# A change to a kernel

A Trainium2 kernel in raw Bass. Each change is traced through the code before it is run; then its result is given, and at the end why.

## The inputs

The reference program's inputs, by name, type and shape:

~~~text
x: float32 [625, 768]
src: int32 [10000]
dst: int32 [10000]
edge_type_4: int32 [10000]
L0_gnn_W1: float32 [4, 768, 768]
L0_gnn_root1: float32 [768, 768]
L0_gnn_b1: float32 [768]
L0_gnn_W2: float32 [4, 768, 768]
L0_gnn_root2: float32 [768, 768]
L0_gnn_b2: float32 [768]
L0_gnn_W3: float32 [4, 768, 768]
L0_gnn_root3: float32 [768, 768]
L0_gnn_b3: float32 [768]
L1_gnn_W1: float32 [768, 768]
L1_gnn_b1: float32 [768]
L1_gnn_W2: float32 [768, 768]
L1_gnn_b2: float32 [768]
L2_gnn_W1: float32 [768, 1024]
L2_gnn_a_src1: float32 [4, 256]
L2_gnn_a_dst1: float32 [4, 256]
L2_gnn_b1: float32 [1024]
L2_gnn_g1: float32 [1024]
L2_gnn_be1: float32 [1024]
L2_gnn_Wr1: float32 [768, 1024]
L2_gnn_br1: float32 [1024]
L2_gnn_W2: float32 [1024, 768]
L2_gnn_a_src2: float32 [1, 768]
L2_gnn_a_dst2: float32 [1, 768]
L2_gnn_b2: float32 [768]
L2_gnn_g2: float32 [768]
L2_gnn_be2: float32 [768]
L2_gnn_Wr2: float32 [1024, 768]
L2_gnn_br2: float32 [768]
L3_gnn_W1: float32 [768, 768]
L3_gnn_a_src1: float32 [8, 96]
L3_gnn_a_dst1: float32 [8, 96]
L3_gnn_b1: float32 [768]
L3_gnn_W2: float32 [768, 768]
L3_gnn_a_src2: float32 [1, 768]
L3_gnn_a_dst2: float32 [1, 768]
L3_gnn_b2: float32 [768]
~~~

## The kernel

This version passes the check below. Parts that the changes do not touch are left out, as marked.

~~~python
from contextlib import ExitStack
import concourse.bass as bass
from concourse import mybir
F32 = mybir.dt.float32
F32R = mybir.dt.float32r
BF16 = mybir.dt.bfloat16
FP16 = mybir.dt.float16
I32 = mybir.dt.int32
I16 = mybir.dt.int16
ALU = mybir.AluOpType
ACT = mybir.ActivationFunctionType
AX = mybir.AxisListType
N = 625
D = 768
E = 10000
BP = 125
NB = N // BP
KC = D // 128
HW = 384
NREL = 4
RLAYERS = 3
ET = E // BP
PAIRS = 2
BUCKETS = PAIRS * NB
BLOCK_TILES = 88
GROUP = BLOCK_TILES // 2
# ... lines 27 to 32 left out
DIGITS = 7
GROUP_WORDS = -(-GROUP // DIGITS)
# ... lines 35 to 68 left out
        self.index = g.index + 1 if g else 0
# ... lines 70 to 142 left out
    for at in halves:
# ... lines 144 to 150 left out
class Memory:
    def __init__(self, nc):
        base = (nc.sbuf_base + 63) // 64 * 64
        def at(name, shape, dt, offset):
            return nc.alloc_sbuf_tensor_at(name, shape, dt, offset=base + offset)
# ... lines 156 to 164 left out
        al = ah + 50112
        ci = al + 50176
        h = ci + 6272
        bias = h + 6208
# ... lines 169 to 179 left out
        self.adj = [at(f"adjacency{r}", [128, NB, NC], F32R, al + (NREL - 1 - r) * 12544)
                    for r in range(NREL)]
# ... lines 182 to 184 left out
        self.bias0 = at("rgcn_bias", [128, RLAYERS, D], F32, bias)
        self.packed = at("packed_sums", [128, NB, NC], F32, ah + 25056)
        self.snapped = at("packed_snapped", [128, 2, NC], F32, ah + 37600)
        self.perm = at("slot_onehot", [128, 2, 128, BATCH], FP16, ah + 25056)
        self.goal = at("tile_onehot", [128, 2, 2, BLOCK_TILES, BATCH], FP16, ah + 29152)
        self.same = at("same_tile", [128, 2, BLOCK_TILES, BATCH], FP16, ah + 34784)
        self.iota_w = at("iota_wide", [128, 128, BATCH], FP16, ah + 37600)
# ... lines 192 to 194 left out
        self.oh_src = at("onehot_src", [128, BLOCK_TILES, BP + 1], BF16, al)
        self.oh_dst = at("onehot_dst", [128, OH_RING, NC], BF16, al + 22176)
        self.iota = at("iota", [128, N + 1], FP16, al + 34720)
        def edge(name, shape, dt, offset):
            return at(name, shape, dt, ci + offset)
        self.edges_i = edge("edges_int", [128, 3, ET], I32, 0)
        self.src_f = edge("src_f", [128, ET], F32, 960)
# ... lines 202 to 208 stand in the diff
        self.later = edge("bucket_after", [128, PAIRS * GROUP_WORDS * DIGITS], F32, 2656)
        self.word_f = edge("word_f", [128, 3 * GROUP_WORDS], F32, 3072)
        self.word_i = edge("tile_words", [128, 3 * GROUP_WORDS + 1], I32, 3168)
        self.tile_no = edge("tile_numbers", [128, PAIRS, GROUP_WORDS * DIGITS], F32, 3264)
        self.lower = edge("lower_buckets", [128, BUCKETS, BUCKETS], F32, 3680)
        self.sizes = edge("lower_sizes", [128, BUCKETS, BUCKETS], F32, 4096)
# ... lines 215 to 221 stand in the diff
        self.tile_f = edge("tile_f", [128, ET], F32, 7200)
        self.col_sums = edge("column_sums", [128, BUCKETS], BF16, 7520)
        self.key_h = edge("key_h", [128, ET], FP16, 8192)
        self.code_h = edge("code_h", [128, ET], FP16, 8352)
        self.slot_h = edge("slot_h", [128, ET], FP16, 8512)
        self.tile_h = edge("tile_h", [128, ET], FP16, 8672)
        self.local_f = edge("local_f", [128, ET], F32, 8832)
        self.s_odd = edge("sorted_odd", [128, BLOCK_TILES], F32, 9760)
        self.s_src = edge("sorted_src", [128, BLOCK_TILES], F32, 10112)
        self.s_val = edge("sorted_value", [128, BLOCK_TILES], F32, 10464)
        self.dst_pair = edge("dst_of_sweep", [128, 3, GROUP], F32, 11520)
        self.before = at("strictly_before", [128, BP], BF16, tail + 3072)
        self.init_rows = at("init_rows", [128, BP], BF16, tail + 3328)
        self.ones_b = at("ones_bf16", [128, 2], BF16, tail + 3584)
        self.degs = at("degrees", [128, NREL, NB], F32, tail)
        self.inv = at("inv_degrees", [128, NREL, NB], F32, tail + 96)
# ... lines 238 to 262 left out
        self.tiles = at("score_tiles", [128, 12, N], F32, ah + 56416)
# ... lines 264 to 275 left out
        self.al = at("al", [128, NB, 2 * HEADS3], F32, ah + 99008)
# ... lines 277 to 300 left out
        self.br1 = [at("br1_first", [128, HW], F32, h + 4096), at("br1_rest", [128, HID - HW], F32, bias + 6272)]
        self.max_scratch = at("max_scratch", [128, N], F32, bias + 6272)
def program(nc, x, src, dst, etype, weights, rgcn_bias, gcn_bias, vec, out):
    ctx = ExitStack()
    with ctx:
        nc.disable_value_cache = True
        mem = Memory(nc)
        ps = ctx.enter_context(nc.psum_tensor("psum", [128, 8 * 512], F32))
        def sem(name):
            return ctx.enter_context(nc.semaphore(name))
        consts_ready = sem("consts_ready")
        counts_cleared = sem("counts_cleared")
        edges_loaded = sem("edges_loaded")
# ... lines 314 to 319 stand in the diff
        ranked = sem("ranked")
        same_ready = sem("same_ready")
# ... lines 322 to 331 left out
        sweep_read = sem("sweep_read")
# ... lines 333 to 362 left out
        vchain = sem("vchain")
# ... lines 364 to 386 left out
        SWEEPS = 3
        READS = NB + 2
# ... lines 389 to 408 left out
        def turn_bank(q, banks):
            return banks[q % len(banks)]
# ... lines 411 to 416 stand in the diff
            for b in range(BATCHES):
                out += [("fill", b), ("perms", b)]
                if 0 <= b - 2 < NB:
                    out.append(("turn", b - 2))
                if 0 <= b - 4 < NB:
                    out.append(("lower", b - 4))
            out += [("weights", 0, RAW), ("sorted",)]
            for s in range(SWEEPS):
                for t in range(GROUP):
                    out.append(("tile", s, t))
                    if (s, t) in WEIGHTS_AFTER:
                        out.append(("weights",) + WEIGHTS_AFTER[s, t])
                    if t in ROOTS_AFTER[s]:
                        out.append(("root",) + roots.pop(0))
                    if s and t >= 14 and t % 5 == 4 and (t - 14) // 5 < NB:
                        out.append(("odd", s - 1, (t - 14) // 5))
                out.append(("sweep", s))
                if s < SWEEPS - 1:
                    out.append(("root",) + roots.pop(0))
# ... lines 436 to 511 left out
        def apart(q, h):
# ... lines 513 to 566 left out
        def _(sp):
            for i, v in enumerate((src, dst, etype)):
                sp.dma_start(mem.edges_i[0:BP, i, :], v.rearrange("(p t) -> p t", t=ET)).then_inc(edges_loaded, 16)
# ... lines 570 to 583 left out
            sp.wait_ge(over_read, 1 + 2 * NREL)
# ... lines 585 to 605 left out
        def _(pool):
            nc.gpsimd.iota(mem.iota[:, :], pattern=[[1, N + 1]], base=0, channel_multiplier=0,
                           allow_small_or_imprecise_dtypes=True)
            nc.gpsimd.memset(mem.ident[:, :], 0.0)
            nc.gpsimd.memset(mem.ones_b[:, :], 1.0)
            nc.gpsimd.memset(mem.before[:, :], 1.0).then_inc(consts_ready, 1)
            pool.wait_ge(consts_ready, 1)
            nc.gpsimd.affine_select(out=mem.ident[:, :], in_=mem.ident[:, :], compare_op=ALU.not_equal, fill=1.0,
# ... lines 614 to 619 stand in the diff
            nc.gpsimd.iota(mem.node[:, 0, :], pattern=[[BP, NB]], base=1, channel_multiplier=1,
                           allow_small_or_imprecise_dtypes=True)
            nc.gpsimd.iota(mem.node[:, 1, :], pattern=[[-BP, NB]], base=N, channel_multiplier=-1,
                           allow_small_or_imprecise_dtypes=True)
            nc.gpsimd.memset(mem.init_rows[0:2, :], -float(MIDDLE))
            nc.gpsimd.memset(mem.init_cols[0:2, :], 1.0).then_inc(consts_ready, 1)
            nc.gpsimd.iota(mem.tile_no[:, :, :], pattern=[[128 * GROUP, PAIRS], [128, GROUP_WORDS * DIGITS]], base=0,
                           channel_multiplier=0, allow_small_or_imprecise_dtypes=True)
            nc.gpsimd.memset(mem.lower[:, :, :], 128.0).then_inc(consts_ready, 1)
            pool.wait_ge(consts_ready, 4)
            nc.gpsimd.affine_select(out=mem.lower[:, :, :], in_=mem.lower[:, :, :], compare_op=ALU.is_gt, fill=0.0,
                                    base=0, pattern=[[1, BUCKETS], [-1, BUCKETS]], channel_multiplier=0
                                    ).then_inc(consts_ready, 1)
            pool.wait_ge(blocks_known, 1)
            nc.gpsimd.memset(mem.init_cols[0:1, :], float(BASE))
# ... lines 635 to 640 stand in the diff
                ins.then_inc(place_steps, 1)
                pool.wait_ge(place_steps, placed[0])
            def place_tiles():
                first, swap = mem.first, mem.swap[0:1, :]
                tiles, later = mem.tile_no[0:1, :, :].rearrange("p a b -> p (a b)"), mem.later[0:1, :]
                place = mem.place[0:1, :, :].rearrange("p a b -> p (a b)")
                words = [mem.word_f[0:1, i * GROUP_WORDS:(i + 1) * GROUP_WORDS] for i in range(3)]
                both = mem.word_f[0:1, 0:PAIRS * GROUP_WORDS]
                pool.wait_ge(sizes_ready, 1)
                nc.gpsimd.tensor_scalar(mem.word_i[0:1, 3 * GROUP_WORDS:], swap, float(GROUP * (BP + 1)), None, ALU.mult)
                place_step(nc.gpsimd.tensor_scalar(place, tiles, first[0:1, 1:2], None, ALU.is_ge))
                for b in range(2, BUCKETS):
                    place_step(nc.gpsimd.tensor_scalar(later, tiles, first[0:1, b:b + 1], float(1 - NB if b == NB else 1),
                                                       ALU.is_ge, ALU.mult))
                    place_step(nc.gpsimd.tensor_tensor(place, place, later, ALU.add))
                place_step(nc.gpsimd.tensor_copy(both, mem.place[0:1, :, DIGITS - 1]))
                for i in reversed(range(DIGITS - 1)):
                    place_step(nc.gpsimd.tensor_scalar(both, both, 8.0, None, ALU.mult))
                    place_step(nc.gpsimd.tensor_tensor(both, both, mem.place[0:1, :, i], ALU.add))
                place_step(nc.gpsimd.tensor_tensor(words[2], words[1], words[0], ALU.subtract))
                place_step(nc.gpsimd.tensor_scalar(words[2], words[2], swap, None, ALU.mult))
                place_step(nc.gpsimd.tensor_tensor(words[2], words[2], words[0], ALU.add))
# ... lines 663 to 778 left out
        def _(act):
# ... lines 780 to 789 left out
            def read_bank(m):
                nc.scalar.activation(mem.packed[0:BP, m, 0:512], bank(m), ACT.Copy).then_inc(sweep_read, 1)
            def read_tails(s):
                act.wait_ge(sweep_done, s + 1)
                act.wait_ge(decoded, s * PER_SWEEP)
                nc.scalar.activation(mem.packed[0:BP, 0:4, 512:NC],
                                     bank(5).rearrange("p (m n) -> p m n", m=4)[:, :, 0:TAIL], ACT.Copy
                                     ).then_inc(sweep_read, 1)
                nc.scalar.activation(mem.packed[0:BP, 4, 512:NC], bank(6, 0, TAIL), ACT.Copy).then_inc(sweep_read, 1)
            def read_odd(s, m):
                t = mem.snapped[0:BP, m % 2, :]
                act.wait_ge(sweep_read, s * READS + (m + 3 if s == SWEEPS - 1 else READS))
                nc.scalar.activation(t, mem.packed[0:BP, m, :], ACT.Copy, bias=SNAP, scale=1.0 / BASE
                                     ).then_inc(snapped, 1)
                act.wait_ge(snapped, s * NB + m + 1)
                if s < 2:
                    o = mem.cnt[0:BP, 2 * s + 1, m, :]
                else:
                    o = mem.odd[0:BP, m, :]
                nc.scalar.activation(o, t, ACT.Copy, bias=-SNAP).then_inc(odd_ready, 1)
# ... lines 810 to 813 left out
            def h_hi(i, m, u, scale=None):
                act.wait_ge(h_done, i + 1)
                p, slot = span(m), i % 2
                if scale is None:
                    nc.scalar.activation(mem.hh[0:p, slot, 0:HW], bank(ring_bank(u), 0, HW, p), ACT.Copy
                                         ).then_inc(h_hi_ready, 1)
                else:
                    nc.scalar.activation(mem.hh[0:p, slot, 0:HW], bank(ring_bank(u), 0, HW, p), ACT.Copy,
                                         scale=scale[0:p, m:m + 1]).then_inc(h_hi_ready, 1)
            def first_split(a, e):
                for c in range(a, e):
                    act.wait_ge(raw_loaded[c % RAW], 16 * (c // RAW + 1))
                    if c >= WRING:
# ... lines 827 to 832 stand in the diff
                if step[0] == "turn":
# ... lines 834 to 839 stand in the diff
                        first_split(*FIRST_SPLITS[step[1:]])
                    if last_sweep is not None:
                        for m in range(2, NB):
                            read_odd(last_sweep, m)
                        last_sweep = None
                elif step[0] == "sweep":
# ... lines 846 to 852 stand in the diff
                        read_odd(step[1], 1)
                        last_sweep = step[1]
            def counts_cast(r, m):
                act.wait_ge(decoded, (SWEEPS - 1) * PER_SWEEP + m + 1)
                p = span(m)
                nc.scalar.activation(mem.adj[r][0:p, m, :], mem.cnt[0:p, r, m, :], ACT.Identity,
                                     bias=mem.offset[0:p, r // 2:r // 2 + 1]).then_inc(adj_ready, 1)
# ... lines 860 to 870 stand in the diff
                if i == H_UNITS + 2:
                    act.wait_ge(gdeg_ready, 1)
                    nc.scalar.activation(mem.deg[0:BP, :], mem.deg[0:BP, :], ACT.Sqrt).then_inc(gsqrt_ready, 1)
            pre_order = list(PRE_SLOTS)
            def load_chunk(c):
# ... lines 876 to 878 left out
                if k == 0:
                    if n >= 2:
                        ends = [x for x, o in enumerate(PRE) if o[2] == LAYERS[o[0]].k - 1]
                        act.wait_ge(pre_used, ends[n - 2] + 1)
                    a, width = q.pieces[p]
                    for side in range(2):
                        act.dma_start(mem.pre_rows[:, n % 2, side, 0:width],
                                      vec[A_ROWS[i][side]][a:a + width].rearrange("(a n) -> a n", a=1)
                                      .to_broadcast([128, width])).then_inc(pre_rows_loaded[n % 2], 16)
# ... lines 888 to 892 left out
            act.wait_ge(over_read, 1 + 2 * NREL)
# ... lines 894 to 918 left out
            def norm(n, source, dest):
                def stage(m):
                    act.wait_ge(shift_ready[n], m + 1)
                    nc.scalar.activation(dest(m), source(m), ACT.Identity, bias=mem.shift[0:BP, m:m + 1],
                                         scale=mem.std[0:BP, m:m + 1]).then_inc(normed[n], 1)
# ... lines 924 to 949 left out
            def keep_row(h):
                act.wait_ge(row_sent, h + 1)
                a = row_col(Q0)
                nc.scalar.activation(kept_row(h), ps[0:BP, a:a + N], ACT.Copy, scale=1.0 - SLOPE).then_inc(row_kept, 1)
# ... lines 954 to 967 left out
            def source_exp(q, h, k):
                t = source_tile(q, h, k)
                act.wait_ge(tile_scored, scored(q, h, k))
                nc.scalar.activation(t, t, ACT.Exp, bias=mem.al_src2[0:BP, k, h:h + 1]).then_inc(tile_exp, 1)
# ... lines 972 to 982 left out
            def feature_product(q, loads={}):
                n = len(q.pieces)
                for g, bank_ in enumerate(q.banks[0:NB * n]):
# ... lines 986 to 1003 left out
                    if g == NB - 1:
                        act.wait_ge(al_turned, q.index + 1)
# ... lines 1006 to 1035 left out
            def out_scaled(q, u, dest):
                act.wait_ge(z_ready, (u if q.index == 0 else len(Q0.units) + u // 2) + 1)
# ... lines 1038 to 1044 left out
                nc.scalar.activation(dest, bank(q.out_bank(u), 0, width), ACT.Copy, scale=z).then_inc(part_read, 1)
# ... lines 1046 to 1128 left out
            def elu_exp(h):
# ... lines 1130 to 1136 left out
                if h < LAST:
                    nc.scalar.activation(strip(h), strip(h), ACT.Relu).then_inc(elu_pos, 1)
# ... lines 1139 to 1143 left out
            def head_read(h):
                act.wait_ge(z_ready, len(Q0.units) + NB + h + 1)
                for m in range(NB):
                    ins = nc.scalar.activation(strip(h)[:, m, :], head_out(h)[:, m, 0:C3], ACT.Copy,
                                               scale=mem.z[0:BP, m, h % 2:h % 2 + 1])
# ... lines 1149 to 1180 left out
        def _(dve):
            steps = [0]
            def link(ins):
                steps[0] += 1
                ins.then_inc(vchain, 1)
                dve.wait_ge(vchain, steps[0])
# ... lines 1187 to 1196 left out
                    ins.then_inc(xT_lo_ready, 1)
            dve.wait_ge(edges_loaded, 48)
            for i, t in enumerate((mem.src_f, mem.dst_f, mem.typ_f)):
# ... lines 1200 to 1224 stand in the diff
            link(nc.vector.tensor_scalar(mem.size_i[:, 0, :], bank(3, 0, BUCKETS, 128), 127.0, None, ALU.add))
            link(nc.vector.tensor_scalar(mem.size_i[:, 1, :], mem.size_i[:, 0, :], 7, None, ALU.logical_shift_right))
            link(nc.vector.tensor_copy(mem.size_f[:, :], mem.size_i[:, 1, :]))
            dve.wait_ge(consts_ready, 5)
            link(nc.vector.tensor_tensor(mem.sizes[:, :, :], mem.lower[:, :, :],
                                         mem.size_f[:, :].unsqueeze(1).to_broadcast([128, BUCKETS, BUCKETS]), ALU.mult))
            link(nc.vector.tensor_reduce(mem.first[:, :], mem.sizes[:, :, :], AX.X, ALU.add))
            nc.vector.tensor_scalar(mem.swap[:, :], mem.first[:, NB:NB + 1], 128.0 * (GROUP + 1), None, ALU.is_ge
                                    ).then_inc(sizes_ready, 1)
            for b in range(BUCKETS):
                ins = nc.vector.scalar_tensor_tensor(mem.ranks[0:BP, b, :], bank(1 + b // NB, b % NB * ET, (b % NB + 1) * ET),
                                                     mem.first[0:BP, b:b + 1], mem.inside[0:BP, b, :], ALU.add, ALU.mult)
            link(ins)
            link(nc.vector.tensor_reduce(mem.tile_f[0:BP, :], mem.ranks[0:BP, :, :].rearrange("p b t -> p t b"),
                                         AX.X, ALU.add))
            link(nc.vector.tensor_copy(mem.rank_i[0:BP, 0, :], mem.tile_f[0:BP, :]))
# ... lines 1241 to 1244 left out
            def over_width(t, b, width):
                return t[0:BP, b * BATCH:(b + 1) * BATCH].unsqueeze(1).to_broadcast([BP, width, BATCH])
            def fill(b):
# ... lines 1248 to 1250 left out
                same = mem.same[0:BP, r, :, :]
                nc.vector.tensor_tensor(same, mem.iota_w[0:BP, 0:BLOCK_TILES, :], over_width(mem.tile_h, b, BLOCK_TILES),
                                        ALU.is_equal).then_inc(same_ready, 1)
# ... lines 1254 to 1259 stand in the diff
                ins.then_inc(perm_ready, 1)
            def sorted_edges():
                dve.wait_ge(sorted_done, 1)
                p, q = bank(0, 0, BLOCK_TILES, 128), bank(0, BLOCK_TILES, 2 * BLOCK_TILES, 128)
                nc.vector.tensor_scalar(mem.s_odd[:, :], q, 256.0, None, ALU.is_ge)
                nc.vector.tensor_scalar(mem.s_src[:, :], q, -128.0, None, ALU.add)
                nc.vector.tensor_copy(mem.dst_pair[:, 0, :], p[:, 0:GROUP])
                nc.vector.tensor_scalar(mem.dst_pair[:, 1, :], p[:, GROUP:], -1024.0, None, ALU.add)
                link(nc.vector.tensor_scalar(mem.first_pair[:, :], p[:, 0:GROUP], -1024.0, None, ALU.add))
# ... lines 1269 to 1274 stand in the diff
                nc.vector.tensor_scalar(mem.offset[:, 0:1], mem.swap[:, :], -float(MIDDLE), float(MIDDLE), ALU.mult, ALU.add)
                nc.vector.tensor_scalar(mem.offset[:, 1:2], mem.swap[:, :], float(MIDDLE), None, ALU.mult)
                link(nc.vector.scalar_tensor_tensor(t, mem.dst_pair[:, 1, :], 1024.0, mem.first_pair[:, :], ALU.add, ALU.subtract))
                link(nc.vector.scalar_tensor_tensor(t, t, mem.swap[:, :], mem.first_pair[:, :], ALU.mult, ALU.add))
            def onehots(s, t):
# ... lines 1280 to 1286 stand in the diff
                                        None, ALU.is_equal).then_inc(onehot_ready, 1)
            def decode(s, m):
                dve.wait_ge(odd_ready, s * NB + m + 1)
                v = mem.packed[0:BP, m, :]
                if s < PAIRS:
                    nc.vector.scalar_tensor_tensor(mem.cnt[0:BP, 2 * s, m, :], mem.cnt[0:BP, 2 * s + 1, m, :], -float(BASE), v,
                                                   ALU.mult, ALU.add).then_inc(decoded, 1)
                else:
                    e, o = mem.even[0:BP, m % 2, :], mem.odd[0:BP, m, :]
                    link(nc.vector.scalar_tensor_tensor(e, o, -float(BASE), v, ALU.mult, ALU.add))
                    for t, at in ((e, added[0]), (o, added[0] + 1)):
                        c = mem.cnt[0:BP, bass.ds(at, 1), m, :].rearrange("p a n -> p (a n)")
                        ins = nc.vector.scalar_tensor_tensor(c, t, 2.0 * MIDDLE, c, ALU.add, ALU.add)
                    ins.then_inc(decoded, 1)
# ... lines 1301 to 1309 left out
            for step in plan:
                if step[0] == "fill":
                    fill(step[1])
                elif step[0] == "sorted":
# ... lines 1314 to 1316 left out
                elif step[0] == "weights":
                    weights_lo(*step[1:])
# ... lines 1319 to 1324 stand in the diff
                elif step[0] == "odd":
                    decode(*step[1:])
            def h_lo(i, m, u, scale=None):
# ... lines 1328 to 1330 left out
                if scale is None:
                    nc.vector.tensor_tensor(o, p, h, ALU.subtract).then_inc(h_lo_ready, 1)
                else:
                    nc.vector.scalar_tensor_tensor(o, p, scale[0:q, m:m + 1], h, ALU.mult, ALU.subtract
                                                   ).then_inc(h_lo_ready, 1)
            dve.wait_ge(decoded, PAIRS * PER_SWEEP)
            link(nc.vector.tensor_reduce(mem.row_sum[0:BP, :], mem.cnt[0:BP, :, :, N].rearrange("p r m -> p m r"),
                                         AX.X, ALU.add))
            for j in range(2):
                ins = nc.vector.scalar_tensor_tensor(mem.flag[0:BP, j, :], mem.row_sum[0:BP, :], float(EXACT - NREL * MIDDLE),
                                                     mem.node[0:BP, j, :], ALU.is_ge, ALU.mult)
            link(ins)
            nc.vector.tensor_reduce(mem.cand[0:BP, :], mem.flag[0:BP, :, :], AX.X, ALU.max).then_inc(cand_ready, 1)
            dve.wait_ge(sweep_done, SWEEPS)
# ... lines 1345 to 1528 left out
                ins.then_inc(wa_ready, 1)
            def beside(l, f, i):
                for c in PRE_SLOTS.get((l, f, i), []):
# ... lines 1532 to 1542 stand in the diff
                    if 4 <= i < 4 + (NREL - 1) * NB:
                        counts_lo(1 + (i - 4) // NB, (i - 4) % NB)
                    if i >= NB:
# ... lines 1546 to 1549 left out
                if l == 0 and f == 1:
# ... lines 1551 to 1554 left out
                    if i == 7:
                        dve.wait_ge(over_done, 2 * NREL + 1)
# ... lines 1557 to 1564 left out
                if l == 1 and f == 1 and i < 2 * NB:
                    if i == 0:
                        dve.wait_ge(res_loaded, 16)
                        dve.wait_ge(over_read, 2 * NREL + 1)
# ... lines 1569 to 1628 left out
            def masks(n):
                m, half = n // 2, n % 2
# ... lines 1631 to 1678 left out
            def scores_begin(q):
# ... lines 1680 to 1684 left out
                dve.wait_ge(al_ready, q.index + 1)
# ... lines 1686 to 1688 left out
                nc.vector.tensor_tensor(lo_, mem.al[0:BP, :, 0:q.heads], hi_.bitcast(F32), ALU.subtract).then_inc(al_split, 1)
# ... lines 1690 to 1830 left out
            def q1_stat(b, half):
                dve.wait_ge(part_read, Q1.unit0 + 2 * b + half + 1)
# ... lines 1833 to 1907 left out
            def last_half(b, half):
                dve.wait_ge(part_done, Q3.unit0 + 2 * b + half + 1)
# ... lines 1910 to 1934 left out
        def _(pe):
# ... lines 1936 to 1981 left out
            def agg1(layer, f, s, after_gemm):
# ... lines 1983 to 1986 left out
                if layer == 0 and s == NB - 1:
                    pe.wait_ge(over_read, 2 * NREL + 3)
# ... lines 1989 to 2007 left out
            def permute(b):
                pe.wait_ge(perm_ready, b + 1)
                for c in range(BATCH):
                    ins = nc.tensor.matmul(bank(0, 0, 2 * BLOCK_TILES, 128), mem.perm[0:BP, b % 2, :, c],
# ... lines 2012 to 2019 left out
            def begin_sweep(s):
                pe.wait_ge(onehot_ready, s * GROUP + 1)
# ... lines 2022 to 2024 left out
                for i, b in enumerate((5, 6, 0, 1, 2, 3, 4)):
                    if s:
                        pe.wait_ge(sweep_read, (s - 1) * READS + i + 1)
                    w = TAIL if b == 6 else 512
                    nc.tensor.matmul(bank(b, 0, w), mem.init_rows[0:2, :], mem.init_cols[0:2, 0:w], start=True, stop=False,
                                     skip_group_check=True)
# ... lines 2031 to 2040 stand in the diff
                n = s * GROUP + t
                place, word, k = pe.alloc_register(f"place{n}"), words[s * GROUP_WORDS + t // DIGITS], t % DIGITS
# ... lines 2043 to 2048 stand in the diff
                    sources = mem.oh_src[:, :, :].rearrange("p t n -> p (t n)")[:, bass.ds(half[0] + t * (BP + 1), BP)]
                for w, o in ((0, ps[0:BP, bass.ds(v * 4, 512)]), (512, ps[0:BP, bass.ds(v + NB * 512, TAIL)])):
                    ins = nc.tensor.matmul(o, sources, mem.oh_dst[:, n % OH_RING, w:w + 512 if w == 0 else NC],
                                           start=False, stop=(t == GROUP - 1), skip_group_check=True)
                ins.then_inc(sweep_done if t == GROUP - 1 else onehot_used, 1)
            count_blocks()
            for step in plan:
                if step[0] == "perms":
                    permute(step[1])
                    if step[1] == BATCHES - 2:
                        load_words()
                elif step[0] == "turn":
                    if step[1] == 0:
                        pe.wait_ge(x_loaded, 16)
                    turn(KC, of(mem.xn), 0, step[1])
                elif step[0] == "root":
# ... lines 2065 to 2071 stand in the diff
                for j in range(2):
                    ins = nc.tensor.matmul(bank(7, 128 + j * BP, 128 + (j + 1) * BP),
                                           mem.cand[0:BP, j:j + 1].to_broadcast([BP, BP]), mem.ident[0:BP, 0:BP],
# ... lines 2075 to 2084 left out
            def dinv_rows():
                pe.wait_ge(dinv_ready, 1)
                pe.wait_ge(over_read, 2 * NREL)
# ... lines 2088 to 2097 left out
            def wait_bank(l, u):
# ... lines 2099 to 2105 left out
                elif v < 0:
                    pe.wait_ge(root_read, (l - 1) * 2 * NB + v + 1)
                elif v % HALF < H_UNITS:
# ... lines 2109 to 2111 left out
            def product(l, f, i):
                u = f * (HALF if l else H_UNITS) + i
                wait_bank(l, u)
                k0 = (f * (L0_CHUNKS // 2) if l else (2 + f * NREL) * KC) + i // NB * KC
# ... lines 2116 to 2122 left out
            def agg(l, f, i):
                r, s = i // NB, i % NB
                n = f * H_UNITS + i
                if l == 0 and f == 0:
# ... lines 2127 to 2132 stand in the diff
                          l * OUT_L + f * H_UNITS + (r - 1) * NB if n or l else None, HX if l + f == 0 else HW)
            def relations(l, f, first=0):
                for i in range(first, H_UNITS):
# ... lines 2136 to 2138 left out
                    if l == 0 and i % NB == 0 and i + f:
                        r = (f * H_UNITS + i) // NB - 1
                        if r < NREL:
# ... lines 2142 to 2144 left out
                    elif l == 0 and f == 1:
# ... lines 2146 to 2207 left out
            def mask_row(n):
                m, half = n // 2, n % 2
# ... lines 2210 to 2231 left out
            def first_piece(q, xh, xl, u0, m):
                pe.wait_ge(xT_lo_ready, u0 + (NB + m + 1 if q.index == 3 else 2 * (m + 1)))
# ... lines 2234 to 2240 left out
                if m == 0:
                    pe.wait_ge(wa_ready, q.index + 1)
# ... lines 2243 to 2274 left out
            def turn_scores(q):
                pe.wait_ge(al_split, q.index + 1)
# ... lines 2277 to 2284 left out
            def send_row(q, h):
                if h == 0:
                    pe.wait_ge(al_copied, q.index + 1)
# ... lines 2288 to 2347 left out
            def sum_tile(q, j, between=None):
# ... lines 2349 to 2352 left out
                if j == 0:
                    pe.wait_ge(gemm_read, q.gemm0 + NB * len(q.pieces))
                    if q.loops:
                        pe.wait_ge(feat_biased, NB * (q.index + 1))
# ... lines 2357 to 2570 left out
~~~

## The check

Each version is built for the chip and then run in the instruction-level simulator with its race detector on. The run must end, and the outputs must be finite and agree with the reference within bounds. A version can fail by a data race, a semaphore race, a deadlock, NaN or inf, wrong values, a read of memory that it has not written, or a refusal by the build. The simulator fills memory that was never written with NaN and refuses most reads of bytes that still belong to an earlier tile. The race detector takes semaphore waits and drains, with what follows from them, as order. Queue order serves between TensorE's matmuls and transposes, except in the row-tile case below; on another engine it does not order a compute instruction's write after an earlier compute instruction's read, whatever the distance. It also counts as data races, when nothing orders them, two engines on one PSUM bank and 32-partition quadrant, reads included; two matmuls from different row tiles of one tiling mode into one bank and quadrant; and two Pool instructions in which different Q7 cores both read or both write the same 16 partitions, the cores being counted from each operand's start partition. A wait on an engine's compute instruction covers its earlier compute instructions. Most reads of SBUF or PSUM bytes last written under another tensor's name are refused, padding included.

## Change 1, to the kernel above

~~~diff
--- before.py
+++ after.py
@@ -202,7 +202,11 @@
         self.dst_f = edge("dst_f", [128, ET], F32, 1280)
         self.typ_f = edge("typ_f", [128, ET], F32, 1600)
         self.code_f = edge("code_f", [128, ET], F32, 1920)
-        self.beyond = at("beyond_bucket", [128, BUCKETS - 1, ET], F32, al + 40000)
+        self.beyond = at("beyond_bucket", [128, BUCKETS - 1, ET], BF16, al + 40000)
+        self.bounds = at("bucket_bounds", [128, BUCKETS - 1, ET], FP16, al + 41440)
+        self.neg_src = at("negative_src", [128, BLOCK_TILES], F32, al + 44480)
+        self.neg_val = at("negative_value", [128, BLOCK_TILES], F32, al + 44832)
+        self.apart = at("src_apart", [128, 4, BP], FP16, al + 45184)
         self.inside = at("inside_bucket", [128, BUCKETS, ET], BF16, al + 42880)
         self.ranks = at("ranks", [128, BUCKETS, ET], F32, al + 44480)
         self.place = edge("tile_block", [128, PAIRS * GROUP_WORDS, DIGITS], F32, 2240)
@@ -215,7 +219,8 @@
         self.first = edge("bucket_first_slot", [128, BUCKETS], F32, 4512)
         self.size_i = edge("bucket_tiles_int", [128, 2, BUCKETS], I32, 4576)
         self.size_f = edge("bucket_tiles", [128, BUCKETS], F32, 4672)
-        self.order_f = edge("order_key", [128, ET], F32, 4736)
+        self.order_h = edge("order_key", [128, ET], FP16, 4736)
+        self.over_block = at("over_block", [128, NB - 1, ET], F32, al + 47680)
         self.first_pair = edge("dst_of_second_pair", [128, GROUP], F32, 5056)
         self.rank_i = edge("rank_int", [128, 3, ET], I32, 5920)
         self.high_f = edge("high_f", [128, ET], F32, 6880)
@@ -314,6 +319,12 @@
         x_loaded = sem("x_loaded")
         bias_loaded = sem("bias_loaded")
         edges_ready = sem("edges_ready")
+        bounds_ready = sem("bounds_ready")
+        key_steps = sem("key_steps")
+        keys_ready = sem("keys_ready")
+        negatives_ready = sem("negatives_ready")
+        apart_ready = sem("apart_ready")
+        source_ready = sem("source_ready")
         blocks_known = sem("blocks_known")
         columns_counted = sem("columns_counted")
         columns_ready = sem("columns_ready")
@@ -411,6 +422,8 @@
         def ring_bank(u):
             return 5 + u % 2
         ROOTS_AFTER = ((8, 17, 26, 35), (14, 24, 34), (22,))
+        ACT_SOURCES = {4 * i: [(0, 4 * i + 11), (1, 4 * i + 3), (1, 4 * i + 5)] for i in range(9)}
+        MADE_BY_ACT = [n for i in sorted(ACT_SOURCES) for n in ACT_SOURCES[i]]
         WEIGHTS_AFTER = {(0, 4): (RAW, RAW + 1), (1, 10): (WRING, 15)}
         def adjacency_plan():
             out, roots = [], [(f, m) for f in range(2) for m in range(NB)]
@@ -614,6 +627,8 @@
                                     base=0, pattern=[[-1, 128]], channel_multiplier=1)
             nc.gpsimd.affine_select(out=mem.before[:, :], in_=mem.before[:, :], compare_op=ALU.is_gt, fill=0.0,
                                     base=0, pattern=[[1, BP]], channel_multiplier=-1).then_inc(consts_ready, 1)
+            nc.gpsimd.iota(mem.bounds[:, :, :], pattern=[[BP, BUCKETS - 1], [0, ET]], base=BP, channel_multiplier=0,
+                           allow_small_or_imprecise_dtypes=True).then_inc(bounds_ready, 1)
             nc.gpsimd.iota(mem.iota_w[:, :, :], pattern=[[1, 128], [0, BATCH]], base=0, channel_multiplier=0,
                            allow_small_or_imprecise_dtypes=True).then_inc(iota_ready, 1)
             nc.gpsimd.memset(mem.ones[:, :], 1.0)
@@ -635,6 +650,27 @@
             nc.gpsimd.memset(mem.pick[:, :, :].bitcast(F32), 0.0)
             nc.gpsimd.memset(mem.dinv[:, :], 0.0)
             nc.gpsimd.memset(mem.oh_dst[:, :, N:NC], 1.0).then_inc(consts_ready, 1)
+            keyed = [0]
+            def key_step(ins):
+                keyed[0] += 1
+                ins.then_inc(key_steps, 1)
+                pool.wait_ge(key_steps, keyed[0])
+            def edge_keys():
+                pool.wait_ge(edges_ready, 1)
+                for b in range(1, NB):
+                    ins = nc.gpsimd.tensor_scalar(mem.over_block[0:BP, b - 1, :], mem.src_f[0:BP, :], float(BP * b), -float(BP),
+                                                  ALU.is_ge, ALU.mult)
+                nc.gpsimd.tensor_scalar(mem.local_f[0:BP, :], mem.high_f[0:BP, :], -512.0, 128.0, ALU.mult, ALU.add)
+                key_step(nc.gpsimd.tensor_scalar(mem.code_f[0:BP, :], mem.typ_f[0:BP, :], 256.0, None, ALU.mult))
+                key_step(nc.gpsimd.tensor_tensor(mem.local_f[0:BP, :], mem.local_f[0:BP, :], mem.code_f[0:BP, :], ALU.add))
+                key_step(nc.gpsimd.tensor_tensor(mem.local_f[0:BP, :], mem.local_f[0:BP, :], mem.src_f[0:BP, :], ALU.add))
+                for b in range(1, NB):
+                    out = mem.local_f if b < NB - 1 else mem.code_h
+                    key_step(nc.gpsimd.tensor_tensor(out[0:BP, :], mem.local_f[0:BP, :], mem.over_block[0:BP, b - 1, :], ALU.add))
+                key_step(nc.gpsimd.tensor_scalar(mem.code_f[0:BP, :], mem.high_f[0:BP, :], 1024.0, None, ALU.mult))
+                nc.gpsimd.tensor_tensor(mem.key_h[0:BP, :], mem.code_f[0:BP, :], mem.dst_f[0:BP, :], ALU.add
+                                        ).then_inc(keys_ready, 1)
+            edge_keys()
             placed = [0]
             def place_step(ins):
                 placed[0] += 1
@@ -827,6 +863,20 @@
                         act.wait_ge(w_used, c - WRING + 1)
                     nc.scalar.activation(mem.wh[:, c % WRING, :], mem.raw[:, c % RAW, :], ACT.Copy
                                          ).then_inc(w_hi_ready, 1)
+            def sources(tiles):
+                act.wait_ge(negatives_ready, 1)
+                at = MADE_BY_ACT.index(tiles[0])
+                for i, (s, t) in enumerate(tiles):
+                    n = s * GROUP + t
+                    if at + i >= 4:
+                        act.wait_ge(source_ready, at + i - 3)
+                    nc.scalar.activation(mem.apart[:, (at + i) % 4, :], mem.iota[:, 0:BP], ACT.Abs, bias=mem.neg_src[:, n:n + 1]
+                                         ).then_inc(apart_ready, 1)
+                for i, (s, t) in enumerate(tiles):
+                    n = s * GROUP + t
+                    act.wait_ge(apart_ready, at + i + 1)
+                    nc.scalar.activation(mem.oh_src[:, n, 0:BP], mem.apart[:, (at + i) % 4, :], ACT.Relu,
+                                         bias=mem.s_val[:, n:n + 1], scale=mem.neg_val[:, n:n + 1]).then_inc(source_ready, 1)
             FIRST_SPLITS = {(0, 4): (10, 15), (1, 0): (15, 16), (1, 4): (16, 2 * WRING)}
             last_sweep = None
             for step in plan:
@@ -834,6 +884,8 @@
                     turn_hi(0, KC, mem.xh, ACT.Copy, step[1])
                     if step[1] in (2, 4):
                         first_split((step[1] - 2) // 2 * RAW, step[1] // 2 * RAW)
+                elif step[0] == "tile" and step[1] == 0 and step[2] in ACT_SOURCES:
+                    sources(ACT_SOURCES[step[2]])
                 elif step[0] == "root":
                     root_out(*step[1:])
                     if step[1:] in FIRST_SPLITS:
@@ -846,7 +898,7 @@
                     read_tails(step[1])
                     for m in range(NB):
                         read_bank(m)
-                        if step[1] == SWEEPS - 1:
+                        if step[1] == SWEEPS - 1 and m == 0:
                             read_odd(step[1], m)
                     if step[1] < SWEEPS - 1:
                         read_odd(step[1], 0)
@@ -860,11 +912,12 @@
             counts_cast(0, 0)
             for i in range(H_LAYER):
                 h_hi(i, i % NB, i)
-                if i < 3:
-                    for m in ((1,), (2, 3), (4,))[i]:
-                        counts_cast(0, m)
-                elif i < 3 + (NREL - 1) * NB:
-                    counts_cast(1 + (i - 3) // NB, (i - 3) % NB)
+                if i < 4:
+                    for m in ((1,), (2, 3), (4,), ())[i]:
+                        read_odd(SWEEPS - 1, m)
+                    counts_cast(0, i + 1)
+                elif i < 4 + (NREL - 1) * NB:
+                    counts_cast(1 + (i - 4) // NB, (i - 4) % NB)
                 if i == NB - 1:
                     nc.scalar.activation(mem.ctot[0:BP, :, :], mem.cnt[0:BP, 0, :, 0:N], ACT.Identity,
                                          bias=mem.offset[0:BP, 0:1]).then_inc(ctot_begun, 1)
@@ -1200,25 +1253,17 @@
                 ins = nc.vector.tensor_copy(t[0:BP, :], mem.edges_i[0:BP, i, :])
             link(ins)
             link(nc.vector.tensor_scalar(mem.high_f[0:BP, :], mem.typ_f[0:BP, :], 2.0, 1.0, ALU.is_ge, ALU.mult))
-            link(nc.vector.scalar_tensor_tensor(mem.order_f[0:BP, :], mem.high_f[0:BP, :], float(N), mem.src_f[0:BP, :],
-                                                ALU.mult, ALU.add))
-            for b in range(1, BUCKETS):
-                ins = nc.vector.tensor_scalar(mem.beyond[0:BP, b - 1, :], mem.order_f[0:BP, :], float(BP * b), None, ALU.is_ge)
-            link(ins)
+            nc.vector.scalar_tensor_tensor(mem.order_h[0:BP, :], mem.high_f[0:BP, :], float(N), mem.src_f[0:BP, :],
+                                           ALU.mult, ALU.add).then_inc(edges_ready, 1)
+            dve.wait_ge(edges_ready, 1)
+            dve.wait_ge(bounds_ready, 1)
+            link(nc.vector.tensor_tensor(mem.beyond[0:BP, :, :],
+                                         mem.order_h[0:BP, :].unsqueeze(1).to_broadcast([BP, BUCKETS - 1, ET]),
+                                         mem.bounds[0:BP, :, :], ALU.is_ge))
             nc.vector.tensor_scalar(mem.inside[0:BP, 0, :], mem.beyond[0:BP, 0, :], -1.0, 1.0, ALU.mult, ALU.add)
             nc.vector.tensor_copy(mem.inside[0:BP, BUCKETS - 1, :], mem.beyond[0:BP, BUCKETS - 2, :])
             nc.vector.tensor_tensor(mem.inside[0:BP, 1:BUCKETS - 1, :], mem.beyond[0:BP, 0:BUCKETS - 2, :],
                                     mem.beyond[0:BP, 1:BUCKETS - 1, :], ALU.subtract).then_inc(blocks_known, 1)
-            link(nc.vector.tensor_reduce(mem.tile_f[0:BP, :], mem.beyond[0:BP, :, :].rearrange("p b t -> p t b"),
-                                         AX.X, ALU.add))
-            nc.vector.scalar_tensor_tensor(mem.key_h[0:BP, :], mem.high_f[0:BP, :], 1024.0, mem.dst_f[0:BP, :],
-                                           ALU.mult, ALU.add)
-            nc.vector.tensor_scalar(mem.local_f[0:BP, :], mem.tile_f[0:BP, :], -float(BP), 128.0, ALU.mult, ALU.add)
-            link(nc.vector.scalar_tensor_tensor(mem.code_f[0:BP, :], mem.high_f[0:BP, :], -2.0, mem.typ_f[0:BP, :],
-                                                ALU.mult, ALU.add))
-            nc.vector.tensor_tensor(mem.local_f[0:BP, :], mem.local_f[0:BP, :], mem.order_f[0:BP, :], ALU.add)
-            link(nc.vector.tensor_scalar(mem.code_f[0:BP, :], mem.code_f[0:BP, :], 256.0, None, ALU.mult))
-            nc.vector.tensor_tensor(mem.code_h[0:BP, :], mem.code_f[0:BP, :], mem.local_f[0:BP, :], ALU.add)
             dve.wait_ge(columns_counted, 1)
             nc.vector.tensor_copy(mem.col_sums[0:ET, :], ps[0:ET, 0:BUCKETS]).then_inc(columns_ready, 1)
             dve.wait_ge(ranked, 1)
@@ -1254,6 +1299,8 @@
                 nc.vector.tensor_tensor(mem.perm[0:BP, r, :, :], mem.iota_w[0:BP, :, :], over_width(mem.slot_h, b, 128),
                                         ALU.is_equal)
                 dve.wait_ge(same_ready, b + 1)
+                if b == 0:
+                    dve.wait_ge(keys_ready, 1)
                 for k, data in enumerate((mem.key_h, mem.code_h)):
                     ins = nc.vector.tensor_tensor(mem.goal[0:BP, r, k, :, :], same, over_width(data, b, BLOCK_TILES),
                                                   ALU.mult)
@@ -1269,6 +1316,9 @@
                 nc.vector.tensor_scalar(mem.s_val[:, :], mem.s_odd[:, :], float(BASE - 1), 1.0, ALU.mult, ALU.add)
                 link(nc.vector.scalar_tensor_tensor(mem.s_src[:, :], mem.s_odd[:, :], -256.0, mem.s_src[:, :],
                                                     ALU.mult, ALU.add))
+            def negatives():
+                nc.vector.tensor_scalar(mem.neg_src[:, :], mem.s_src[:, :], -1.0, None, ALU.mult)
+                nc.vector.tensor_scalar(mem.neg_val[:, :], mem.s_val[:, :], -1.0, None, ALU.mult).then_inc(negatives_ready, 1)
             def last_sweep_keys():
                 t = mem.dst_pair[:, 2, :]
                 nc.vector.tensor_scalar(mem.added_i[0:1, :], mem.swap[0:1, :], -2.0, 2.0, ALU.mult, ALU.add)
@@ -1280,7 +1330,7 @@
                 n = s * GROUP + t
                 if n >= OH_RING:
                     dve.wait_ge(onehot_used, n - OH_RING + 1)
-                if s < PAIRS:
+                if s < PAIRS and (s, t) not in MADE_BY_ACT:
                     nc.vector.tensor_scalar(mem.oh_src[:, n, 0:BP], mem.iota[:, 0:BP], mem.s_src[:, n:n + 1],
                                             mem.s_val[:, n:n + 1], ALU.is_equal, ALU.mult)
                 nc.vector.tensor_scalar(mem.oh_dst[:, n % OH_RING, 0:N], mem.iota[:, 0:N], mem.dst_pair[:, s, t:t + 1],
@@ -1319,6 +1369,8 @@
                 elif step[0] == "lower":
                     turn_lo(0, KC, mem.xh, mem.xl, False, step[1])
                 elif step[0] == "tile":
+                    if step[1:] == (0, 2):
+                        negatives()
                     if step[1:] == (1, 0):
                         last_sweep_keys()
                     onehots(*step[1:])
@@ -1532,11 +1584,10 @@
                     score_weights(c)
                 r, s = i // NB, i % NB
                 if l == 0 and f == 0:
-                    if i == 0:
+                    if i < 4:
+                        decode(SWEEPS - 1, i + 1)
+                    if i == 1:
                         rows_over()
-                    if i < 3:
-                        for m in ((1, 2), (3,), (4,))[i]:
-                            decode(SWEEPS - 1, m)
                     if i == 3:
                         for m in range(NB):
                             counts_lo(0, m)
@@ -2031,10 +2082,12 @@
             words, half = [], []
             def load_words():
                 pe.wait_ge(place_ready, 1)
-                words[:] = nc.values_load_multi_w_load_instructions(
-                    mem.word_i[0:1, 0:3 * GROUP_WORDS], engines=[mybir.EngineType.PE], min_val=0,
-                    max_val=512 * (8 ** DIGITS - 1) // 7)[1]
-                half.append(pe.value_load(mem.word_i[0:1, 3 * GROUP_WORDS:], min_val=0, max_val=GROUP * (BP + 1)))
+                a = len(words)
+                words.extend(nc.values_load_multi_w_load_instructions(
+                    mem.word_i[0:1, a:a + GROUP_WORDS], engines=[mybir.EngineType.PE], min_val=0,
+                    max_val=512 * (8 ** DIGITS - 1) // 7)[1])
+                if len(words) == 3 * GROUP_WORDS:
+                    half.append(pe.value_load(mem.word_i[0:1, 3 * GROUP_WORDS:], min_val=0, max_val=GROUP * (BP + 1)))
             def tile_sums(s, t):
                 if t == 0:
                     begin_sweep(s)
@@ -2043,6 +2096,8 @@
                 pe.reg_alu(place, word >> 3 * k if k else word, 896, ALU.bitwise_and)
                 v = pe.snap(place, donate=True, min_val=0, max_val=128 * (NB - 1))
                 pe.wait_ge(onehot_ready, n + 1)
+                if (s, t) in MADE_BY_ACT:
+                    pe.wait_ge(source_ready, MADE_BY_ACT.index((s, t)) + 1)
                 if s < PAIRS:
                     sources = mem.oh_src[:, n, 0:BP]
                 else:
@@ -2065,7 +2120,9 @@
                     early(*step[1:])
                 elif step[0] == "tile":
                     tile_sums(*step[1:])
-            pe.wait_ge(sweep_read, SWEEPS * READS)
+                    if step[1] < SWEEPS - 1 and step[2] == 20:
+                        load_words()
+            pe.wait_ge(sweep_read, (SWEEPS - 1) * READS + 2)
             def broadcast_rows():
                 pe.wait_ge(cand_ready, 1)
                 pe.wait_ge(early_read, 2 * NB)
@@ -2127,6 +2184,8 @@
                     pe.wait_ge(adj_ready, i + 1)
                     if s == NB - 1:
                         pe.wait_ge(over_read, 2 * (r + 1))
+                if l == 0 and f == 0 and i == 0:
+                    pe.wait_ge(sweep_read, SWEEPS * READS)
                 if l and f == 0 and i == 0:
                     pe.wait_ge(xT_lo_ready, (l + 1) * UNITS)
                 aggregate(mem.adj[r], s, n % 2, l * H_LAYER + n, s == NB - 2,
~~~

### Trace

**1. The diff, in order.**
- Memory: `beyond` becomes BF16. New in `al`: `bounds`, `neg_src`, `neg_val`, `apart`, `over_block`. `order_f` becomes `order_h` (FP16).
- Six semaphores are added. `edges_ready` was declared before.
- `ACT_SOURCES` and `MADE_BY_ACT` split the source one-hots between ScalarE and VectorE.
- Pool: an iota into `bounds`, and `edge_keys`, which makes `code_h` and `key_h`.
- ScalarE: `sources`; the last sweep keeps only `read_odd(2, 0)`, and odds 1 to 4 move into h units 0 to 3; casts of later relations start at unit 4.
- VectorE: one comparison for `beyond`, the key block removed, a `keys_ready` wait, `negatives`, decodes one per unit, `rows_over` at unit 1.
- PE: words loaded in three parts, a `source_ready` wait, the wait after the sweeps falls from 21 to 16, and 21 is waited at the first `agg`.

**2. Bytes.** `BUCKETS` = 10, `ET` = 80.
- `beyond`: 9·80·2 = 1440, al+40000 to 41440.
- `bounds`: 1440, to 42880, where `inside` begins; `inside` ends at 44480.
- `ranks`: 3200, 44480 to 47680. `over_block`: 4·80·4 = 1280, to 48960, below `ci` = al+50176.
- `neg_src` 44480 to 44832, `neg_val` to 45184, `apart` 4·125·2 = 1000, to 46184. These three share bytes with `ranks`.

Are ranks still needed when `negatives()` writes? Their last shown read is the `tensor_reduce` into `tile_f`, inside `link`, ahead of all fills. `negatives` runs at tile (0, 2). The new tensors are written on all 128 partitions under their own names before ScalarE reads them. `adj[0]`, at al+37632, overlaps all of this, but its casts wait on `decoded`, past every reader. Closed.

**3. Comparison.** `order_h` reaches 625+624 = 1249 and `bounds` reaches 1125, both exact in FP16. VectorE waits `edges_ready` 1 for its own write and `bounds_ready` 1 for Pool's. Could Pool be stuck behind `blocks_known`, which VectorE raises only later? The iota with `bounds_ready` precedes `pool.wait_ge(blocks_known, 1)`, so no cycle. The broadcast is [125, 9, 80] on both sides, and 0/1 is exact in BF16.

**4. Keys.** Old code: 256(typ−2·high) + 128 + order − 125·tile. With order = 625·high + src and tile = 5·high + block, it is 256·typ − 512·high + 128 + src − 125·block. New: `local_f` = −512·high + 128, plus 256·typ, plus src, plus four terms of −125 where src ≥ 125b. Equal. The trip b = 4 writes `code_h`. `key_h` = 1024·high + dst, at most 1648, exact.

Ordering: the four `over_block` writes carry no increment. The first `key_step` is issued after them and after `local_f`, and a wait on a compute instruction covers its engine's earlier compute instructions. Rewriting `code_f` with 1024·high follows a waited `key_step`, so its earlier reader is done. Inputs: `edges_ready` comes from an instruction after the linked writes of `src_f`, `dst_f`, `typ_f` and `high_f`. All operands start at partition 0, and they lie in SBUF, since the Trainium skill's GPSIMD page bars PSUM. `goal` reads both keys after `dve.wait_ge(keys_ready, 1)`; later fills follow it. `edge_keys` waits for nothing that follows fill 0, so no cycle.

**5. ScalarE one-hots.** i = 0 gives (0,11), (1,3), (1,5); i = 4 gives (0,27), (1,19), (1,21); i = 8 gives (0,43), (1,35), (1,37). That is 27 distinct tiles, and index 3i is the first of each triple.

Value: Relu(val − val·|k − src|) is val on a match and 0 otherwise, the differences being integers. An empty slot has src = −128 and never matches. Differences reach 252, exact in FP16. The skill's ScalarE page gives func(scale·in + bias) with per-partition pointers for both and lists relu and abs among the functions.

Ring of `apart`: entry k waits `source_ready` ≥ k−3, the reader of entry k−4. For k = 4 (i = 1) it needs 1, already issued at i = 0; for k = 26 it needs 23, while 24 were issued by then. Each second activation waits `apart_ready` = k+1. Closed.

**6. Inputs and consumers of the one-hots.** `negatives_ready` sits on the second negation, after the final `link` of `sorted_edges`, so `s_val`, `s_src` and both negatives are ordered. `iota` arrives through VectorE's earlier `consts_ready` 5 wait. VectorE skips exactly `MADE_BY_ACT`. PE waits index+1: 1 for (0,11), 4 for (0,15), 27 for (1,37).

Can sweep 2, whose half is dynamic, read an unordered tile? PE has passed `source_ready` 27 in sweep 1, and `onehot_ready` covers VectorE's tiles. `oh_src` has 88 slots, so nothing is recycled.

Cycle? ScalarE at (0,0) waits for VectorE at (0,2), which needs no `onehot_used` unless the ring is under three slots; `OH_RING` is not shown, but `oh_dst` spans 12544 bytes up to `iota` at rows of about 1254, so ten fit. PE's tile (0,4i+11) needs the ScalarE step at 4i, whose roots come after earlier tiles. No cycle.

**7. Words.** `GROUP_WORDS` = 7. The loads cover 0..6, then 7..13 after tile (0,20), then 14..20 after (1,20). Sweep 1 first uses word 7 and sweep 2 word 14. `half` is loaded when the length is 21, before sweep 2. The total of registers is unchanged.

**8. Last sweep.** `READS` = 7. The two tail reads give 15 and 16, the banks 17 to 21. PE passes at 16 and may write ring banks 5 and 6, whose only shown readers are the two tails, now finished. Do banks 0 to 4 collide? The shown `broadcast_rows` uses bank 7, and `agg(0,0,0)` waits `SWEEPS * READS` = 21 before `aggregate`. Closed on the printed lines.

**9. `snapped`, two slots.** `read_odd(2, 3)` rewrites slot 1, read by the second activation of odd 1. Its `sweep_read` wait, 14+6 = 20, is for bank 3, now issued before odd 1, so that wait no longer covers the reader. Is there another? `read_odd(2, 2)` waits `snapped` ≥ 13 on an activation issued after odd 1's reader, and so covers it. Odd 4 against odd 2 is covered by odd 3's wait, 14. Odd 2 against odd 0 is covered by odd 1's. No race.

**10. Units.** ScalarE unit i: `h_hi(i)`, odd i+1, cast (0,i+1), which waits `decoded` 10+i+2. VectorE unit i does `decode(2, i+1)`, which needs that odd. Whether `h_lo(i)` stands before or after it, it needs only `h_hi(i)`, issued earlier. Unit 4 casts (1,0), unit 18 casts (3,4): 20 casts in PE's order, and cast j precedes `h_hi(j)`. At unit 3 VectorE decodes 4 first, then runs `counts_lo(0, m)`; ScalarE's cast (0,4) depends only on that decode. `ctot` at unit 4 follows all five.

**11. Moved `rows_over`.** Its body, and the places of `odd`, `even` and the low counts, are left out. It now runs later, after `decode(2, 2)`. PE's visible need of its product is `over_read` at s = NB−1, unit 4. No printed line contradicts this, though an overlap with `snapped` cannot be excluded.

**12. Weighing.** No fault follows from the printed lines. The riskiest new access is the delayed `snapped` rewrite in `read_odd(2, 3)`, closed by `act.wait_ge(snapped, s * NB + m + 1)` in the preceding odd; next is PE's early entry into banks 5 and 6, closed by the tails being the first two increments. The forecast is a pass, with remaining doubt in the unseen bodies of step 11.

Verdict before the run: it passes the check (chance of passing: 80 in 100).

### Result

The version passed the check. It also gave the right result on a Trainium2 chip.

## Why change 1 passed

A near version failed with a data race:

~~~text
RaceCondition: Single-core race (core 0)
WRITE(rank_int_104) without proper synchronization with prior op READ(over_block_102) which is Pool instruction #36, but this WRITE is only synchronized with Pool instructions through #21.
Prior Instruction I-478 :  PL TensorTensor wait:S[key_steps]>=5 out=[dt.float32@local_f_112_set:[[80, 125], [1, 80]]] in=[dt.float32@local_f_112_set:[[80, 125], [1, 80]], dt.float32@over_block_102_set+160:[[320, 125], [1, 80]]] op=AluOpType.add  update:S[key_steps]++1
Current Instruction I-3126 : DVE TensorCopy wait:S[vchain]>=10 out=[dt.int32@rank_int_104_set:[[240, 125], [1, 80]]] in=[dt.float32@tile_f_106_set:[[80, 125], [1, 80]]]  update:S[vchain]++1
~~~

From that version to this one:

~~~diff
--- before.py
+++ after.py
@@ -221,5 +221,5 @@
         self.size_f = edge("bucket_tiles", [128, BUCKETS], F32, 4672)
         self.order_h = edge("order_key", [128, ET], FP16, 4736)
-        self.over_block = edge("over_block", [128, NB - 1, ET], F32, 5248)
+        self.over_block = at("over_block", [128, NB - 1, ET], F32, al + 47680)
         self.first_pair = edge("dst_of_second_pair", [128, GROUP], F32, 5056)
         self.rank_i = edge("rank_int", [128, 3, ET], I32, 5920)
~~~

The easiest place to break is the scratch of `edge_keys`. Pool fills and reads `over_block` while VectorE goes on to the ranks, and VectorE first waits for the keys in fill 0: `dve.wait_ge(keys_ready, 1)`. Its copy into `rank_i` comes earlier, so no semaphore orders that copy after Pool's reads. Only separate bytes keep the two apart.

The passing line is `self.over_block = at("over_block", [128, NB - 1, ET], F32, al + 47680)`. `ranks` ends at 44480 + 3200 = 47680 and `over_block` at 48960, below `ci` at al + 50176. `adj[0]` covers these bytes later, but its casts wait on `decoded`, which VectorE raises after its `keys_ready` wait.

The near version put `over_block` at edge offset 5248, so it ran to 6528. `rank_i` occupies 5920 to 6880. The message names Pool's add I-478 reading `over_block_102_set+160`, block index 2, bytes 5888 to 6208. I-3126 writes the first row of `rank_i`, bytes 5920 to 6240. They share 288 bytes, and VectorE was synchronized with Pool only through #21, while the read is #36.

The deciding rule comes from the message: a write needs synchronization with an earlier read of the same bytes on another engine. The near version on a chip: not run.

The trace in hindsight. The forecast was right. Step 2 decided the real risk: it placed `over_block` at 47680 to 48960, after `ranks` and below `ci`, and ordered the `adj[0]` casts behind `decoded`. It did not say that VectorE has no wait on the keys before the `rank_i` copy, which is why separate bytes matter, and step 12 ranked `snapped` and banks 5 and 6 as riskier. Step 10 is false where it gives ScalarE unit i the odd i+1, and step 1 where it spreads odds 1 to 4 over h units 0 to 3: `((1,), (2, 3), (4,), ())[i]` puts odd 1 in unit 0, odds 2 and 3 in unit 1, odd 4 in unit 2 and none in unit 3. Each odd is still issued no later than the unit whose decode needs it, so the conclusion stands. Step 11 rested on the left-out body of `rows_over`, and step 8 on the printed users of banks 5 and 6. The pass settles both for the race detector, and the chip run gave the right result.

To carry over. When part of a computation moves to another engine with new scratch, add up the scratch's byte range and compare it with every tensor the first engine writes before its first wait on the moved work. Here that wait stands only in fill 0, after the copy into `rank_i`.
